# A change to a kernel

A Trainium2 kernel in raw Bass. Each change is traced through the code before it is run; then its result is given, and at the end why.

## The inputs

From the reference program:

~~~python
kernel_name = 'mk_gnn_resnorm_d4_gnn_r32_0bece4'
~~~

The reference program's inputs, by name, type and shape:

~~~text
x: float32 [50000, 96]
src: int32 [50000]
dst: int32 [50000]
edge_attr_96: float32 [50000, 96]
edge_weight: float32 [50000]
L0_gnn_W1: float32 [96, 96]
L0_gnn_W1_loop: float32 [96, 96]
L0_gnn_b1: float32 [96]
L0_gnn_W2: float32 [96, 96]
L0_gnn_W2_loop: float32 [96, 96]
L0_gnn_b2: float32 [96]
L1_gnn_Wq: float32 [96, 96]
L1_gnn_bq: float32 [96]
L1_gnn_Wk: float32 [96, 96]
L1_gnn_bk: float32 [96]
L1_gnn_We: float32 [96, 96]
L1_gnn_be: float32 [96]
L1_gnn_Wv: float32 [96, 96]
L1_gnn_bv: float32 [96]
L2_gnn_W1: float32 [96, 96]
L2_gnn_b1: float32 [96]
L2_gnn_W2: float32 [96, 96]
L2_gnn_b2: float32 [96]
~~~

## The kernel

This version passes the check below. Parts that the changes do not touch are left out, as marked.

~~~python
import math
from contextlib import ExitStack
import concourse.bass as bass
from concourse import mybir
F32 = mybir.dt.float32
I32 = mybir.dt.int32
BF16 = mybir.dt.bfloat16
ALU = mybir.AluOpType
ACT = mybir.ActivationFunctionType
AX = mybir.AxisListType
P = 128
T = 4
GR = P * T
EPS = 1e-5
FAR = 1 << 20
PAD = 1 << 16
SRC, DST, WEIGHT, END_DST, START_DST, SLOT, FIRST, INV_DEG, IS_END, HALF_INV = range(10)
NF = 10
# ... lines 19 to 25 stand in the diff
    "C": dict(weighted=1, end_kept=1, scanned=1, src_turned=1, edge_turned=1, edge_cols=1, e_done=1, e_cols=1,
              conv_done=1, summed=1, half=1, y1=1, ln1_dve=7, ln1_act=3),
    "D": dict(src_turned=1, own_turned=1, src_cols=1, filled=1, k_done=1, q_done=1, v_done=1, score=2,
              sum_done=1, exped=1, clipped=1, msg=1, scanned=1, z_scanned=1, z_guarded=1, attn=2, y_turned=1,
# ... lines 30 to 46 stand in the diff
class Step:
    def __init__(self, g, s, h, groups):
        self.g, self.s, self.h, self.groups = g, s, h, groups
        self.s2 = s % 2
    def back(self, n):
        if isinstance(self.g, int) and self.g < n:
            return None
        s = (self.s - n) % DEPTH
        return Step(self.g - n, s, self.h + (self.s - n - s) // DEPTH, self.groups)
# ... lines 56 to 63 left out
    def of(self, st, part=None):
        return self.sem, self.base + self.per * st.g + (self.per if part is None else part)
class DmaSignal:
    def __init__(self, sems, bases, per):
        self.sems, self.bases, self.per = sems, bases, per
    def of(self, st):
        return self.sems[st.s], self.bases[st.s] + 16 * self.per * (st.h + 1)
def ticks(eng, groups, delay, body):
    warm = -(-(delay + DEPTH) // DEPTH)
    def tick(n, u, j):
        def at(k):
            s = (u - k) % DEPTH
            g = n - k
            if isinstance(g, int) and not 0 <= g < groups:
                return None
            return Step(g, s, j + (u - k - s) // DEPTH, groups)
        body(at)
    for n in range(DEPTH * warm):
        tick(n, n % DEPTH, n // DEPTH)
    rounds = (groups - 1) // DEPTH
    assert rounds > warm
    with eng.Fori(warm, rounds) as j:
        for u in range(DEPTH):
            tick(DEPTH * j + u, u, j)
    for n in range(DEPTH * rounds, groups + delay):
        tick(n, n % DEPTH, n // DEPTH)
def gnn_kernel(nc, a, out):
    N, D = a["x"].shape
    E = a["src"].shape[0]
    NG = -(-E // GR)
    NG += NG % 2
    EP = NG * GR
    C = EP // P
    NLAST = N - (NG - 1) * GR
    ROW = 2 * (2 + D)
    X_PART, OWN_PART = slice(2, 2 + D), slice(2 + D, 2 + 2 * D)
# ... lines 100 to 121 left out
    x1_t = dram("x1_t", (2 * EP, D))
    x2_t = dram("x2_t", (2 * EP, D))
    x3_t = dram("x3_t", (2 * EP, D))
    mean_t = dram("mean_t", (EP + 1, D))
    def groups(t):
        return t.rearrange("(g p t) d -> g p (t d)", p=P, t=T)
    nodes_in = a["x"][0:(NG - 1) * GR, :]
    nodes_out = out[0:(NG - 1) * GR, :]
    with ExitStack() as ctx:
        def sb(name, shape, dt=F32):
            return ctx.enter_context(nc.sbuf_tensor(name, shape, dt))
        def sem(name):
            return ctx.enter_context(nc.semaphore(name))
        deep_rows = [sb(f"deep_rows{i}", [P, DEPTH, T, D]) for i in range(4)]
# ... lines 136 to 138 left out
        row_tiles = [sb(f"rows{i}", [P, 2, T, D]) for i in range(7)]
# ... lines 140 to 158 left out
        psum = [ctx.enter_context(nc.psum_tensor(f"bank{i}", [P, GR], F32)) for i in range(8)]
# ... lines 160 to 220 left out
        def settle(eng):
            eng.sem_inc(s_settled, 1)
# ... lines 223 to 235 left out
        def flat(tile):
            return tile.rearrange("p t d -> p (t d)")
# ... lines 238 to 253 left out
        def ln_stats(dve, sg, n, st, y):
            for t in range(T):
                last = dve.bn_stats(ln_tiles[n - 1][0][:, st.s2, t, :], y[:, t, :])
            last.then_inc(sg[f"ln{n}_dve"].sem, 1)
        def ln_aggr(dve, sg, n, st):
            stats, mv, _ = ln_tiles[n - 1]
            d, ac = sg[f"ln{n}_dve"], sg[f"ln{n}_act"]
            dve.wait_ge(*d.of(st, 1))
            if old := st.back(2):
                dve.wait_ge(*ac.of(old))
            settle(dve)
            for t in range(T):
                last = dve.bn_aggr(mv[:, st.s2, t, :], stats[:, st.s2, t, :])
            last.then_inc(d.sem, 1)
        def ln_root(act, sg, n, st):
            _, mv, sc = ln_tiles[n - 1]
            d, ac = sg[f"ln{n}_dve"], sg[f"ln{n}_act"]
            act.wait_ge(*d.of(st, 2))
            act.activation(sc[:, st.s2, 1, :], mv[:, st.s2, :, 1], ACT.Ln, bias=eps_col[:, 0:1]).then_inc(ac.sem, 1)
            act.wait_ge(*ac.of(st, 1))
            act.activation(sc[:, st.s2, 2, :], sc[:, st.s2, 1, :], ACT.Exp, scale=-0.5).then_inc(ac.sem, 1)
        def ln_newton(dve, sg, n, st, i, mask=None):
            _, mv, sc = ln_tiles[n - 1]
            d, ac = sg[f"ln{n}_dve"], sg[f"ln{n}_act"]
            r0, t1, t2, r, nb = (sc[:, st.s2, k, :] for k in (2, 3, 4, 5, 6))
            if i == 0:
                dve.wait_ge(*ac.of(st, 2))
                dve.scalar_tensor_tensor(t1, mv[:, st.s2, :, 1], EPS, r0, ALU.add, ALU.mult).then_inc(d.sem, 1)
            elif i == 1:
                dve.wait_ge(*d.of(st, 3))
                dve.scalar_tensor_tensor(t2, t1, -0.5, r0, ALU.mult, ALU.mult).then_inc(d.sem, 1)
            elif i == 2:
                dve.wait_ge(*d.of(st, 4))
                dve.scalar_tensor_tensor(r, t2, 1.5, r0, ALU.add, ALU.mult).then_inc(d.sem, 1)
                if mask is not None:
                    dve.wait_ge(*d.of(st, 5))
                    dve.tensor_tensor(r, r, mask, ALU.mult).then_inc(d.sem, 1)
            elif ac.per == 3:
                dve.wait_ge(*d.of(st, d.per - 1))
                dve.scalar_tensor_tensor(nb, mv[:, st.s2, :, 0], -1.0, r, ALU.mult, ALU.mult).then_inc(d.sem, 1)
        def ln_apply_dve(dve, sg, n, st, y, result):
            _, mv, sc = ln_tiles[n - 1]
            dve.wait_ge(*sg[f"ln{n}_dve"].of(st, 5))
            settle(dve)
            for t in range(T):
                last = dve.tensor_scalar(result[:, t, :], y[:, t, :], mv[:, st.s2, t, 0:1],
                                         sc[:, st.s2, 5, t:t + 1], ALU.subtract, ALU.mult)
            last.then_inc(sg[f"ln{n}_dve"].sem, 1)
        def ln_apply_act(act, sg, n, st, y, result):
            _, _, sc = ln_tiles[n - 1]
            act.wait_ge(*sg[f"ln{n}_dve"].of(st))
            for t in range(T):
                last = act.activation(result[:, t, :], y[:, t, :], ACT.Identity,
                                      bias=sc[:, st.s2, 6, t:t + 1], scale=sc[:, st.s2, 5, t:t + 1])
            last.then_inc(sg[f"ln{n}_act"].sem, 1)
        @block.sync
        def _(sp):
# ... lines 311 to 365 left out
            def free(*signals_of_old):
                for sig, old in signals_of_old:
                    if old:
                        sp.wait_ge(*sig.of(old))
                        settle(sp)
            def load_meta(st, sig, g):
                sp.dma_start(meta[:, st.s, :, :], meta_g[g]).then_inc(sig.sems[st.s], 16)
            def load_flags(st, sig, table, g):
                sp.dma_start(flag[:, st.s, :], table[bass.ds(g * GR, GR)].unsqueeze(0).to_broadcast([D, GR]))\
                    .then_inc(sig.sems[st.s], 16)
            def save(st, sig, made, tile, table, g=None):
                sp.wait_ge(*made.of(st))
                settle(sp)
                sp.dma_start(groups(table)[st.g if g is None else g], tile).then_inc(sig.sems[st.s], 16)
            def load_rows(st, sig, tile, table, g):
                sp.dma_start(flat(tile[:, st.s]), groups(table)[g]).then_inc(sig.sems[st.s], 16)
            def load_source(st, sig, g):
                sp.dma_start(srcs[:, st.s, :, :], source_g[g]).then_inc(sig.sems[st.s], 16)
            def finish(sg, *names):
                for n in names:
                    for s in range(DEPTH):
                        sp.wait_ge(sg[n].sems[s], sg[n].bases[s] + 16 * sg[n].per * in_slot[s])
# ... lines 388 to 394 stand in the diff
                    load_meta(st, sg["meta_in"], st.g)
                if st := at(1):
                    old = st.back(DEPTH)
                    free((sg["node_stored"], old), (sg["y1"], old))
                    if isinstance(st.g, int) and st.g == NG - 1:
                        sp.dma_start(nodes[0:NLAST // T, st.s, :, X_PART],
                                     a["x"][(NG - 1) * GR:N, :].rearrange("(p t) d -> p t d", t=T))\
                            .then_inc(sg["x_in"].sems[st.s], 16)
                    else:
                        sp.dma_start(nodes[:, st.s, :, X_PART],
                                     nodes_in.rearrange("(g p t) d -> g p t d", p=P, t=T)[st.g])\
                            .then_inc(sg["x_in"].sems[st.s], 16)
                if st := at(3):
                    sp.wait_ge(*sg["own_part"].of(st))
                    settle(sp)
                    sp.dma_start(node_t[:, 2:ROW].rearrange("(g p t) d -> g p t d", p=P, t=T)[st.g],
                                 nodes[:, st.s, :, 2:ROW]).then_inc(sg["node_stored"].sems[st.s], 16)
# ... lines 412 to 424 stand in the diff
                    free((sb_["weighted"], old), (sb_["own_in"], old))
                    load_meta(st, sb_["meta_in"], st.g)
                if st := at(2):
# ... lines 428 to 435 stand in the diff
                    sp.dma_start(source_g[st.g], srcs[:, st.s, :, :]).then_inc(sb_["ids_stored"].sems[st.s], 16)
                    sp.wait_ge(*sb_["own_in"].of(st))
                    settle(sp)
                    sp.dma_start(x_own.rearrange("(g p t) d -> g p t d", p=P, t=T)[st.g],
# ... lines 440 to 460 stand in the diff
            def phase_c_from(edge_table):
                def phase_c(at):
                    if st := at(0):
                        free((sc["src_in"], st.back(DEPTH)))
                        load_source(st, sc["source_in"], st.g)
                    if st := at(2):
                        old = st.back(DEPTH)
                        free((sc["end_kept"], old))
                        load_meta(st, sc["meta_in"], st.g)
# ... lines 470 to 472 left out
                        elif isinstance(st.g, int) and st.g == NG - 1:
                            sp.dma_start(flat(ea[0:NLAST // T, st.s]),
                                         edge_table[(NG - 1) * GR:E, :].rearrange("(p t) d -> p (t d)", t=T))\
                                .then_inc(sc["edge_in"].sems[st.s], 16)
# ... lines 477 to 483 left out
                    if st := at(4):
                        sp.wait_ge(*sc["e_cols"].of(st))
                        settle(sp)
                        sp.dma_start(e_t[st.g], e_c[0:D, st.s2, :]).then_inc(sc["e_stored"].sems[st.s], 16)
# ... lines 488 to 499 left out
            def phase_d(at):
# ... lines 501 to 503 left out
                if st := at(2):
# ... lines 505 to 509 left out
                    sp.dma_start(e_c[0:D, st.s, :], e_t[g]).then_inc(sd["edge_in"].sems[st.s], 16)
# ... lines 511 to 516 left out
            def phase_e(at):
                if st := at(0):
                    free((se["src_in"], st.back(DEPTH)))
                    load_source(st, se["source_in"], NG - 1 - st.g)
                if st := at(2):
                    g = NG - 1 - st.g
                    old = st.back(DEPTH)
                    free((se["scanned"], old))
                    load_flags(st, se["meta_in"], flags_b, g)
                    free((se["y2"], old))
                    load_rows(st, se["x_in"], xo, x2_t, g)
# ... lines 528 to 533 stand in the diff
                    load_source(st, sf["source_in"], NG - 1 - st.g)
                if st := at(2):
                    g = NG - 1 - st.g
                    old = st.back(DEPTH)
# ... lines 538 to 545 stand in the diff
                if st := at(0):
                    free((sh["src_in"], st.back(DEPTH)))
                    load_source(st, sh["source_in"], NG - 1 - st.g)
                if st := at(2):
                    g = NG - 1 - st.g
                    old = st.back(DEPTH)
                    free((sh["scanned"], old))
                    load_flags(st, sh["meta_in"], flags_b, g)
# ... lines 554 to 560 left out
        def gather(pool, tile, table, index, sig, st):
            pool.indirect_dma_start(out=tile, out_offset=None, in_=table,
                                    in_offset=bass.IndirectOffsetOnAxis(ap=index, axis=0),
                                    bounds_check=table.shape[0] - 1, oob_is_err=False).then_inc(sig.sems[st.s], 16)
        def scatter(pool, table, index, tile, sig, st, scale=1):
            pool.indirect_dma_start(out=table, out_offset=bass.IndirectOffsetOnAxis(ap=index, axis=0), in_=tile,
                                    in_offset=None, bounds_check=scale * (N - 1), oob_is_err=False)\
                .then_inc(sig.sems[st.s], 16)
        @block.gpsimd
        def _(pool):
# ... lines 571 to 611 left out
            def phase_a(at):
# ... lines 613 to 621 left out
            def phase_b(at):
# ... lines 623 to 668 left out
            def results(s, at):
                if st := at(3):
                    pool.wait_ge(*s["ln1_act"].of(st))
# ... lines 672 to 682 left out
        def _(pe):
            pe.wait_ge(s_pads, 5)
            pe.wait_ge(s_prep, 5)
            pe.matmul(psum[0][:, 0:1], ones[:, :], small[:, 0:1], start=True, stop=True).then_inc(s_prep_pe, 1)
            pe.wait_ge(s_pool_const, 7)
            pe.wait_ge(s_prep, 16)
            pe.transpose(psum[1][0:1, 0:P], small[:, 2:3], ident[:, :]).then_inc(s_prep_pe, 1)
            pe.transpose(psum[2][0:1, 0:P], small[:, 3:4], ident[:, :]).then_inc(s_prep_pe, 1)
            pe.wait_ge(s_prep, 20)
            pe.matmul(psum[3][:, 0:1], row1[0:1, 2, :], ones[0:1, 0:1], start=True, stop=True).then_inc(s_prep_pe, 1)
            pe.matmul(psum[4][:, 0:1], row1[0:1, 3, :], ones[0:1, 0:1], start=True, stop=True).then_inc(s_prep_pe, 1)
            pe.wait_ge(s_weights, 16 * (len(w) + len(bias_of)))
            sg = signals("A")
            nodes = wide_rows
# ... lines 697 to 699 left out
            def phase_a(at):
# ... lines 701 to 706 left out
                if st := at(0):
                    pe.wait_ge(*sg["x_in"].of(st))
                    if old := st.back(2):
                        pe.wait_ge(*sg["x_cols"].of(old))
                    turn(pe, st.s2, nodes[:, st.s, :, X_PART]).then_inc(sg["x_turned"].sem, 1)
                if st := at(2):
                    pe.wait_ge(*sg["h_cols"].of(st))
                    if old := st.back(2):
                        pe.wait_ge(*sg["half"].of(old))
                    times(pe, 6 + st.s2, (h_c[:, st.s2], w["L0_gnn_W2_loop"][:, :]))\
                        .then_inc(sg["loop2_done"].sem, 1)
                if st := at(1):
                    pe.wait_ge(*sg["h_rows"].of(st))
                    if old := st.back(2):
                        pe.wait_ge(*sg["h_cols"].of(old))
# ... lines 722 to 729 stand in the diff
                if st := at(4):
                    pe.wait_ge(*sb_["h_cols"].of(st))
                    if old := st.back(1):
                        pe.wait_ge(*sb_["own_part"].of(old))
                    times(pe, 6, (h_c[:, st.s2], w["L0_gnn_W2_loop"][:, :])).then_inc(sb_["loop2_done"].sem, 1)
                if st := at(3):
                    pe.wait_ge(*sb_["conv_out"].of(st))
# ... lines 737 to 766 stand in the diff
            seg, ea_c, e_c = col_tiles[:3]
            pe.wait_ge(s_phase, 3)
            def phase_c(at):
                if st := at(2):
                    pe.wait_ge(*sc["scanned"].of(st))
                    if old := st.back(2):
                        pe.wait_ge(*sc["summed"].of(old))
                    times(pe, 6 + st.s2, (seg[0:D, st.s2], w["L0_gnn_W2"][:, :])).then_inc(sc["conv_done"].sem, 1)
                if st := at(1):
# ... lines 776 to 780 left out
                    if old := st.back(2):
                        pe.wait_ge(*sc["scanned"].of(old))
                    turn(pe, 2 + st.s2, xw[:, st.s2]).then_inc(sc["src_turned"].sem, 1)
# ... lines 784 to 794 left out
            def phase_d(at):
                if st := at(5):
# ... lines 797 to 804 left out
                    turn_back(pe, bank, y_c[0:D, st.s2]).then_inc(sd["y_turned"].sem, 1)
# ... lines 806 to 820 left out
                if st := at(0):
# ... lines 822 to 825 left out
                    pe.wait_ge(*sd["src_in"].of(st))
                    if old := st.back(1):
                        pe.wait_ge(*sd["src_cols"].of(old))
                    turn(pe, 0, xs[:, st.s]).then_inc(sd["src_turned"].sem, 1)
# ... lines 830 to 832 left out
            seg, rst, g_c = col_tiles[:3]
            pe.wait_ge(s_phase, 5)
            def phase_e(at):
                if st := at(2):
                    pe.wait_ge(*se["mlp_hidden"].of(st))
                    if old := st.back(2):
                        pe.wait_ge(*se["y2"].of(old))
                    times(pe, 6 + st.s2, (g_c[:, st.s2], w["L2_gnn_W2"][:, :])).then_inc(se["mlp2_done"].sem, 1)
                if st := at(0):
                    pe.wait_ge(*se["x_in"].of(st))
# ... lines 843 to 845 left out
                    pe.wait_ge(*se["src_in"].of(st))
                    turn(pe, st.s2, xs[:, st.s]).then_inc(se["src_turned"].sem, 1)
# ... lines 848 to 853 left out
            for phase, reader in (("F", "conv_out"), ("G", "y2")):
                s = signals(phase)
                xs, seg = deep_rows[0], col_tiles[0]
                pe.wait_ge(s_phase, PHASES.index(phase) + 1)
                def phase_fg(at):
                    if st := at(0):
                        pe.wait_ge(*s["src_in"].of(st))
                        if old := st.back(2):
                            pe.wait_ge(*s["scanned"].of(old))
                        turn(pe, st.s2, xs[:, st.s]).then_inc(s["src_turned"].sem, 1)
                    if st := at(1):
                        pe.wait_ge(*s["scanned"].of(st))
                        if old := st.back(2):
                            pe.wait_ge(*s[reader].of(old))
                        turn_back(pe, 2 + st.s2, seg[0:D, st.s2]).then_inc(s["y_turned"].sem, 1)
                ticks(pe, NG, 1, phase_fg)
        @block.scalar
        def _(act):
            act.preload_act_table_set("natural_log_exp_and_others")
            def store(st, sig, made, tile, table, g):
                act.wait_ge(*made.of(st))
# ... lines 875 to 881 stand in the diff
            def phase_a(at):
                if st := at(1):
                    act.wait_ge(*sg["loop1_done"].of(st))
                    act.activation(nodes[:, st.s, :, OWN_PART], rows_of(2 + st.s2), ACT.Copy)\
                        .then_inc(sg["own_part"].sem, 1)
                    if old := st.back(2):
                        act.wait_ge(*sg["h_turned"].of(old))
                        act.wait_ge(*sg["h_stored"].of(old))
                    act.activation(h[:, st.s2], rows_of(2 + st.s2), ACT.Relu).then_inc(sg["h_rows"].sem, 1)
                if st := at(0):
                    act.wait_ge(*sg["x_turned"].of(st))
                    if old := st.back(2):
                        act.wait_ge(*sg["loop1_done"].of(old))
                    act.activation(x_c[0:D, st.s2], psum[st.s2][0:D, :], ACT.Copy).then_inc(sg["x_cols"].sem, 1)
                if st := at(2):
                    act.wait_ge(*sg["loop2_done"].of(st))
                    if old := st.back(2):
# ... lines 899 to 921 stand in the diff
                if st := at(4):
                    act.wait_ge(*sb_["loop2_done"].of(st))
                    if old := st.back(2):
                        act.wait_ge(*sb_["own_part_stored"].of(old))
                    act.activation(own2[:, st.s2], rows_of(6), ACT.Copy).then_inc(sb_["own_part"].sem, 1)
                if st := at(3):
                    act.wait_ge(*sb_["h_turned"].of(st))
# ... lines 929 to 944 stand in the diff
                    if old := st.back(2):
# ... lines 946 to 964 stand in the diff
            act.wait_ge(s_phase, 3)
            def phase_c(at):
                if st := at(4):
                    if old := st.back(2):
                        act.wait_ge(*sc["x1_stored"].of(old))
                    ln_apply_act(act, sc, 1, st, y1[:, st.s2], x1[:, st.s2])
                if st := at(2):
                    act.wait_ge(*sc["summed"].of(st))
                    if old := st.back(2):
                        act.wait_ge(*sc["y1"].of(old))
                    act.activation(half[:, st.s2], hsum[:, st.s2], ACT.Relu, scale=0.5).then_inc(sc["half"].sem, 1)
# ... lines 976 to 991 left out
            x2, y_r = row_tiles[:2]
# ... lines 993 to 995 left out
            def phase_d(at):
                if st := at(8):
                    store(st, sd["x1_stored"], sd["ln1_act"], flat(x2[:, st.s2]), x2_t, NG - 1 - st.g)
                if st := at(3):
# ... lines 1000 to 1003 left out
                    act.activation(ex_c[0:D, st.s2], psum[5][0:D, :], ACT.Exp).then_inc(sd["exped"].sem, 1)
                if st := at(7):
                    if old := st.back(2):
                        act.wait_ge(*sd["x1_stored"].of(old))
# ... lines 1008 to 1016 left out
                if st := at(0):
                    act.wait_ge(*sd["src_turned"].of(st))
                    if old := st.back(DEPTH):
                        act.wait_ge(*sd["v_done"].of(old))
                    act.activation(xs_c[0:D, st.s], psum[0][0:D, :], ACT.Copy).then_inc(sd["src_cols"].sem, 1)
            ticks(act, NG, 8, phase_d)
            se = signals("E")
            y2, x3 = row_tiles[:2]
            seg, rst, g_c = col_tiles[:3]
            act.wait_ge(s_phase, 5)
            def phase_e(at):
                if st := at(5):
                    store(st, se["x1_stored"], se["ln1_act"], flat(x3[:, st.s2]), x3_t, NG - 1 - st.g)
                if st := at(4):
                    if old := st.back(2):
                        act.wait_ge(*se["x1_stored"].of(old))
                    ln_apply_act(act, se, 1, st, y2[:, st.s2], x3[:, st.s2])
                if st := at(3):
                    ln_root(act, se, 1, st)
                if st := at(1):
                    act.wait_ge(*se["mlp1_done"].of(st))
                    if old := st.back(2):
                        act.wait_ge(*se["mlp2_done"].of(old))
                    act.activation(g_c[0:D, st.s2], psum[4 + st.s2][0:D, :], ACT.Relu)\
# ... lines 1041 to 1047 stand in the diff
                    store(st, sf["x1_stored"], sf["conv_out"], flat(mean[:, st.s2]), mean_t[0:EP, :],
                          NG - 1 - st.g)
                if st := at(1):
                    act.wait_ge(*sf["y_turned"].of(st))
                    if old := st.back(2):
                        act.wait_ge(*sf["x1_stored"].of(old))
                    for t in range(T):
# ... lines 1055 to 1060 stand in the diff
            act.wait_ge(s_phase, 7)
            def phase_g(at):
                if st := at(2):
                    ln_root(act, sh, 1, st)
                    if old := st.back(2):
                        act.wait_ge(*sh["ids_out"].of(old))
                    ln_apply_act(act, sh, 1, st, y2[:, st.s2], res[:, st.s2])
            ticks(act, NG, 2, phase_g)
        @block.vector
        def _(dve):
# ... lines 1071 to 1180 left out
            def weigh(s, st, rows, result):
                dve.wait_ge(*s["src_in"].of(st))
                if old := st.back(2):
                    dve.wait_ge(*s["src_turned"].of(old))
                weight = f32(meta[:, st.s, :, WEIGHT:WEIGHT + 1]).to_broadcast([P, T, D])
                dve.tensor_tensor(result[:, st.s2], rows, weight, ALU.mult).then_inc(s["weighted"].sem, 1)
            def scan(s, st, name, result, slot, data, backward, used=None):
                order = backwards if backward else (lambda ap: ap)
                carry = 0 if backward else GR - 1
                initial = 0.0
                if old := st.back(1):
                    dve.wait_ge(*s[name].of(old))
                    initial = result[0:D, slot(old), carry:carry + 1]
                if used:
                    dve.wait_ge(*used)
                dve.tensor_tensor_scan(order(result[0:D, slot(st), :]), order(flag[:, st.s, :]), order(data),
                                       initial=initial, op0=ALU.mult, op1=ALU.add).then_inc(s[name].sem, 1)
            def s2(st):
                return st.s2
            def mix(s, st, own, half, y):
                dve.wait_ge(*s["half"].of(st))
                if old := st.back(2):
                    dve.wait_ge(*(s["ln1_dve"] if s["ln1_act"].per == 2 else s["ln1_act"]).of(old))
                dve.scalar_tensor_tensor(y[:, st.s2], own, 1.5, half[:, st.s2], ALU.mult, ALU.add)\
# ... lines 1205 to 1266 stand in the diff
                    dve.wait_ge(*sb_["flags_in"].of(st))
                    old = st.back(2)
                    scan(sb_, st, "scanned", seg, s2, psum[1][0:D, :], False, old and sb_["conv_done"].of(old))
                if st := at(0):
                    q = sb_["ids_made"]
                    dve.wait_ge(*sb_["meta_in"].of(st))
                    weigh(sb_, st, src_rows[:, st.s, :, X_PART], xw)
                    if old := st.back(DEPTH):
                        dve.wait_ge(*sb_["ids_stored"].of(old))
                    places = src_rows[:, st.s, :, 0:2].bitcast(I32)
# ... lines 1277 to 1283 stand in the diff
            dve.wait_ge(s_phase, 3)
            def phase_c(at):
                if st := at(3):
                    mix(sc, st, x[:, st.s], half, y1)
                if st := at(4):
                    for i in range(4):
                        ln_newton(dve, sc, 1, st, i, end_mask[:, st.s, :])
                if st := at(2):
                    dve.wait_ge(*sc["conv_done"].of(st))
                    dve.wait_ge(*sc["x_in"].of(st))
                    if old := st.back(2):
                        dve.wait_ge(*sc["half"].of(old))
                    dve.tensor_tensor(hsum[:, st.s2], rows_of(6 + st.s2), own2[:, st.s], ALU.add)\
                        .then_inc(sc["summed"].sem, 1)
                if st := at(3):
                    dve.wait_ge(*sc["y1"].of(st))
# ... lines 1300 to 1302 left out
                if st := at(1):
                    dve.wait_ge(*sc["src_turned"].of(st))
# ... lines 1305 to 1307 left out
                if st := at(0):
                    dve.wait_ge(*sc["meta_in"].of(st))
                    weigh(sc, st, hs[:, st.s], xw)
                    if old := st.back(DEPTH):
                        dve.wait_ge(*sc["ln1_dve"].of(old))
# ... lines 1313 to 1319 left out
            def phase_d(at):
                norm, last, sums, score, fill = at(7), at(6), at(3), at(2), at(1)
                if st := last:
                    q = sd["divided"]
                    bank = 6 + st.s2
                    dve.wait_ge(*sd["y_turned"].of(st))
# ... lines 1326 to 1328 left out
                if st := fill:
                    dve.wait_ge(*sd["meta_in"].of(st))
# ... lines 1331 to 1388 left out
            y2, x3 = row_tiles[:2]
            seg, rst, g_c = col_tiles[:3]
            dve.wait_ge(s_phase, 5)
            def phase_e(at):
                if st := at(3):
                    dve.wait_ge(*se["mlp2_done"].of(st))
                    if old := st.back(2):
                        dve.wait_ge(*se["ln1_act"].of(old))
                    dve.tensor_tensor(y2[:, st.s2], rows_of(6 + st.s2), xo[:, st.s], ALU.add)\
                        .then_inc(se["y2"].sem, 1)
# ... lines 1399 to 1401 left out
                if st := at(1):
                    dve.wait_ge(*se["meta_in"].of(st))
                    dve.wait_ge(*se["src_turned"].of(st))
# ... lines 1405 to 1409 left out
                if st := at(3):
                    dve.wait_ge(*se["y2"].of(st))
                    ln_stats(dve, se, 1, st, y2[:, st.s2])
                if st := at(1):
                    dve.wait_ge(*se["scanned"].of(st))
                    if old := st.back(2):
                        dve.wait_ge(*se["mlp1_done"].of(old))
                    dve.tensor_tensor(rst[0:D, st.s2], psum[2 + st.s2][0:D, :], seg[0:D, st.s2], ALU.add)\
                        .then_inc(se["rst"].sem, 1)
                if st := at(3):
                    ln_aggr(dve, se, 1, st)
            ticks(dve, NG, 4, phase_e)
# ... lines 1422 to 1433 stand in the diff
            dve.wait_ge(s_phase, 7)
            def phase_g(at):
                if st := at(2):
                    dve.wait_ge(*sh["y_turned"].of(st))
                    dve.wait_ge(*sh["index_in"].of(st))
                    if old := st.back(2):
                        dve.wait_ge(*sh["ln1_act"].of(old))
                    dve.wait_ge(*sh["x_in"].of(st))
                    dve.scalar_tensor_tensor(t1[:, st.s2], mo[:, st.s], 0.5, xo[:, st.s], ALU.mult, ALU.add)\
                        .then_inc(sh["y1"].sem, 1)
                    dve.wait_ge(*sh["y1"].of(st))
# ... lines 1445 to 1448 left out
                    last.then_inc(sh["y2"].sem, 1)
                    dve.wait_ge(*sh["y2"].of(st))
                    ln_stats(dve, sh, 1, st, y2[:, st.s2])
                    ln_aggr(dve, sh, 1, st)
                if st := at(0):
                    dve.wait_ge(*sh["meta_in"].of(st))
                    dve.wait_ge(*sh["src_turned"].of(st))
# ... lines 1456 to 1480 left out
~~~

## The check

Each version is built for the chip and then run in the instruction-level simulator with its race detector on. The run must end, and the outputs must be finite and agree with the reference within bounds. A version can fail by a data race, a semaphore race, a deadlock, NaN or inf, wrong values, a read of memory that it has not written, or a refusal by the build. The simulator fills memory that was never written with NaN and refuses most reads of bytes that still belong to an earlier tile. The race detector takes semaphore waits and drains, with what follows from them, as order. Queue order serves between TensorE's matmuls and transposes, except in the row-tile case below; on another engine it does not order a compute instruction's write after an earlier compute instruction's read, whatever the distance. It also counts as data races, when nothing orders them, two engines on one PSUM bank and 32-partition quadrant, reads included; two matmuls from different row tiles of one tiling mode into one bank and quadrant; and two Pool instructions in which different Q7 cores both read or both write the same 16 partitions, the cores being counted from each operand's start partition. A wait on an engine's compute instruction covers its earlier compute instructions. Most reads of SBUF or PSUM bytes last written under another tensor's name are refused, padding included.

## Change 1, to the kernel above

~~~diff
--- before.py
+++ after.py
@@ -19,7 +19,7 @@
 DEPTH = 4
 ENGINE_SIGNALS = {
     "A": dict(x_turned=1, x_cols=1, loop1_done=1, own_part=1, h_rows=1, h_turned=1, h_cols=1, loop2_done=1,
-              half=1, y1=1, ln1_dve=6, ln1_act=2, ln2_dve=6, ln2_act=3),
+              half=1, y1=1, ln1_dve=6, ln1_act=2),
     "B": dict(weighted=1, ids_made=2, scanned=1, src_turned=1, conv_done=1, summed=1, conv_out=1, h_turned=1,
               h_cols=1, loop2_done=1, own_part=1, x2_turned=1, x2_cols=1, mlp1_done=1, mlp_hidden=1,
               mlp2_done=1, y2=1, ln2_dve=6, ln2_act=3, ln1_dve=6, ln1_act=3),
@@ -30,17 +30,17 @@
               divided=3, ln1_dve=6, ln1_act=3),
     "E": dict(src_turned=1, own_turned=1, scanned=1, rst=1, mlp1_done=1, mlp_hidden=1, mlp2_done=1,
               y2=1, ln1_dve=6, ln1_act=3),
-    "F": dict(src_turned=1, scanned=1, y_turned=1, conv_out=1),
+    "F": dict(src_turned=1, scanned=1, y_turned=1, conv_out=1, ln1_dve=6, ln1_act=3),
     "G": dict(src_turned=1, scanned=1, y_turned=1, y1=1, y2=1, ln1_dve=6, ln1_act=3),
 }
 DMA_SIGNALS = {
-    "A": dict(meta_in=1, x_in=1, ids_out=4, node_stored=1, h_stored=1, x1_stored=1, x2_stored=1),
+    "A": dict(meta_in=1, x_in=1, ids_out=4, node_stored=1, h_stored=1, x1_stored=1),
     "B": dict(meta_in=1, flags_in=1, x_in=1, src_in=4, own_in=4, own_out=1, conv_stored=1, own_part_stored=1,
-              x2_stored=1, ids_stored=1, x1_stored=1),
+              x2_stored=1, x3_stored=1, ids_stored=1),
     "C": dict(source_in=1, meta_in=1, flags_in=1, x_in=2, edge_in=1, src_in=4, e_stored=1, x1_stored=1),
     "D": dict(source_in=1, meta_in=1, x_in=1, edge_in=1, src_in=4, x1_stored=1),
     "E": dict(source_in=1, meta_in=1, x_in=1, src_in=4, x1_stored=1),
-    "F": dict(source_in=1, meta_in=2, src_in=4, x1_stored=1),
+    "F": dict(source_in=1, meta_in=2, x_in=1, src_in=4, x1_stored=1, result_stored=1),
     "G": dict(source_in=1, meta_in=1, index_in=1, x_in=2, src_in=4, ids_out=4),
 }
 PHASES = "ABCDEFG"
@@ -388,7 +388,7 @@
                 sp.sem_inc(s_phase, 1)
             sg = signals("A")
             nodes = wide_rows
-            half, h, y1, x1, x2 = row_tiles[:5]
+            half, h, y1, x1 = row_tiles[:4]
             def phase_a(at):
                 if st := at(0):
                     free((sg["ids_out"], st.back(DEPTH)))
@@ -412,13 +412,11 @@
                     save(st, sg["h_stored"], sg["h_rows"], flat(h[:, st.s2]), h_t, NG + st.g)
                 if st := at(5):
                     save(st, sg["x1_stored"], sg["ln1_dve"], flat(x1[:, st.s2]), x1_t, NG + st.g)
-                if st := at(6):
-                    save(st, sg["x2_stored"], sg["ln2_act"], flat(x2[:, st.s2]), x2_t, NG + st.g)
-            ticks(sp, NG, 6, phase_a)
-            finish(sg, "node_stored", "h_stored", "x1_stored", "x2_stored", "ids_out")
+            ticks(sp, NG, 5, phase_a)
+            finish(sg, "node_stored", "h_stored", "x1_stored", "ids_out")
             sb_ = signals("B")
-            x2 = deep_rows[0]
-            xw, hsum, h, y2, x3, res, own2 = row_tiles
+            x1, x2 = deep_rows[:2]
+            xw, hsum, h, y2, x3, own2 = row_tiles[:6]
             def phase_b(at):
                 if st := at(0):
                     old = st.back(DEPTH)
@@ -428,8 +426,8 @@
                     old = st.back(DEPTH)
                     free((sb_["scanned"], old))
                     load_flags(st, sb_["flags_in"], flags_f, st.g)
-                    free((sb_["y2"], old))
-                    load_rows(st, sb_["x_in"], x2, x2_t, NG + st.g)
+                    free((sb_["ln1_act"], old))
+                    load_rows(st, sb_["x_in"], x1, x1_t, NG + st.g)
                 if st := at(3):
                     sp.wait_ge(*sb_["ids_made"].of(st))
                     settle(sp)
@@ -440,21 +438,13 @@
                                  wide_rows[:, st.s, :, X_PART]).then_inc(sb_["own_out"].sems[st.s], 16)
                 if st := at(4):
                     save(st, sb_["conv_stored"], sb_["conv_out"], flat(h[:, st.s2]), h_t)
-                if st := at(5):
-                    save(st, sb_["x2_stored"], sb_["ln2_act"], flat(x3[:, st.s2]), x3_t, NG + st.g)
+                    save(st, sb_["x2_stored"], sb_["ln1_act"], flat(x2[:, st.s]), x2_t, NG + st.g)
                 if st := at(6):
                     save(st, sb_["own_part_stored"], sb_["own_part"], flat(own2[:, st.s2]), own_part)
-                if st := at(7):
-                    sp.wait_ge(*sb_["ln1_act"].of(st))
-                    settle(sp)
-                    if isinstance(st.g, int) and st.g == NG - 1:
-                        sp.dma_start(out[(NG - 1) * GR:N, :].rearrange("(p t) d -> p (t d)", t=T),
-                                     flat(res[0:NLAST // T, st.s2])).then_inc(sb_["x1_stored"].sems[st.s], 16)
-                    else:
-                        sp.dma_start(groups(nodes_out)[st.g], flat(res[:, st.s2]))\
-                            .then_inc(sb_["x1_stored"].sems[st.s], 16)
-            ticks(sp, NG, 7, phase_b)
-            finish(sb_, "own_out", "conv_stored", "own_part_stored", "x2_stored", "ids_stored", "x1_stored")
+                if st := at(8):
+                    save(st, sb_["x3_stored"], sb_["ln2_act"], flat(x3[:, st.s2]), x3_t, NG + st.g)
+            ticks(sp, NG, 8, phase_b)
+            finish(sb_, "own_out", "conv_stored", "own_part_stored", "x2_stored", "x3_stored", "ids_stored")
             sc = signals("C")
             hs, own2, x, ea = deep_rows
             x1, e_c = row_tiles[4], col_tiles[2]
@@ -528,6 +518,7 @@
             ticks(sp, NG, 2, phase_e)
             finish(se, "x1_stored")
             sf = signals("F")
+            x3, res = deep_rows[1], row_tiles[1]
             def phase_f(at):
                 if st := at(0):
                     free((sf["src_in"], st.back(DEPTH)))
@@ -538,8 +529,19 @@
                     free((sf["scanned"], old), (sf["conv_out"], old))
                     load_flags(st, sf["meta_in"], flags_b, g)
                     load_meta(st, sf["meta_in"], g)
-            ticks(sp, NG, 2, phase_f)
-            finish(sf, "x1_stored")
+                    free((sf["ln1_act"], old))
+                    load_rows(st, sf["x_in"], x3, x3_t, NG + st.g)
+                if st := at(4):
+                    sp.wait_ge(*sf["ln1_act"].of(st))
+                    settle(sp)
+                    if isinstance(st.g, int) and st.g == NG - 1:
+                        sp.dma_start(out[(NG - 1) * GR:N, :].rearrange("(p t) d -> p (t d)", t=T),
+                                     flat(res[0:NLAST // T, st.s2])).then_inc(sf["result_stored"].sems[st.s], 16)
+                    else:
+                        sp.dma_start(groups(nodes_out)[st.g], flat(res[:, st.s2]))\
+                            .then_inc(sf["result_stored"].sems[st.s], 16)
+            ticks(sp, NG, 4, phase_f)
+            finish(sf, "x1_stored", "result_stored")
             sh = signals("G")
             xs, xo, mo = deep_rows[:3]
             def phase_g(at):
@@ -722,8 +724,8 @@
                     turn(pe, 4 + st.s2, h[:, st.s2]).then_inc(sg["h_turned"].sem, 1)
             ticks(pe, NG, 2, phase_a)
             sb_ = signals("B")
-            xw, hsum, h, y2, x3, res, own2 = row_tiles
-            x2 = deep_rows[0]
+            xw, hsum, h, y2, x3, own2 = row_tiles[:6]
+            x2 = deep_rows[1]
             seg, x2_c, g_c, h_c = col_tiles[:4]
             pe.wait_ge(s_phase, 2)
             def phase_b(at):
@@ -737,30 +739,32 @@
                     if old := st.back(1):
                         pe.wait_ge(*sb_["h_cols"].of(old))
                     turn(pe, 5, h[:, st.s2]).then_inc(sb_["h_turned"].sem, 1)
-                if st := at(2):
+                if st := at(5):
                     pe.wait_ge(*sb_["mlp_hidden"].of(st))
                     if old := st.back(1):
                         pe.wait_ge(*sb_["y2"].of(old))
                     times(pe, 4, (g_c[:, st.s2], w["L2_gnn_W2"][:, :])).then_inc(sb_["mlp2_done"].sem, 1)
+                if st := at(2):
                     pe.wait_ge(*sb_["scanned"].of(st))
                     if old := st.back(1):
                         pe.wait_ge(*sb_["summed"].of(old))
                     times(pe, 3, (seg[0:D, st.s2], w["L0_gnn_W1"][:, :])).then_inc(sb_["conv_done"].sem, 1)
-                if st := at(1):
+                if st := at(4):
                     pe.wait_ge(*sb_["x2_cols"].of(st))
                     if old := st.back(1):
                         pe.wait_ge(*sb_["mlp_hidden"].of(old))
                     times_cols(pe, 2, x2_c[:, st.s2], w["L2_gnn_W1"][:, :]).then_inc(sb_["mlp1_done"].sem, 1)
+                if st := at(1):
                     pe.wait_ge(*sb_["weighted"].of(st))
                     if old := st.back(1):
                         pe.wait_ge(*sb_["scanned"].of(old))
                     turn(pe, 1, xw[:, st.s2]).then_inc(sb_["src_turned"].sem, 1)
-                if st := at(0):
-                    pe.wait_ge(*sb_["x_in"].of(st))
+                if st := at(3):
+                    pe.wait_ge(*sb_["ln1_act"].of(st))
                     if old := st.back(1):
                         pe.wait_ge(*sb_["x2_cols"].of(old))
                     turn(pe, 0, x2[:, st.s]).then_inc(sb_["x2_turned"].sem, 1)
-            ticks(pe, NG, 4, phase_b)
+            ticks(pe, NG, 5, phase_b)
             sc = signals("C")
             ea = deep_rows[3]
             xw = row_tiles[0]
@@ -875,7 +879,7 @@
                 act.dma_start(groups(table)[g], tile).then_inc(sig.sems[st.s], 16)
             sg = signals("A")
             nodes = wide_rows
-            half, h, y1, x1, x2 = row_tiles[:5]
+            half, h, y1, x1 = row_tiles[:4]
             x_c, h_c = col_tiles[:2]
             act.wait_ge(s_phase, 1)
             act.wait_ge(s_pads, 5)
@@ -899,23 +903,18 @@
                         act.wait_ge(*sg["y1"].of(old))
                     act.activation(half[:, st.s2], rows_of(6 + st.s2), ACT.Relu, scale=0.5)\
                         .then_inc(sg["half"].sem, 1)
-                if st := at(4):
-                    if old := st.back(2):
-                        act.wait_ge(*sg["x2_stored"].of(old))
-                    ln_apply_act(act, sg, 2, st, x1[:, st.s2], x2[:, st.s2])
                 if st := at(1):
                     act.wait_ge(*sg["h_turned"].of(st))
                     if old := st.back(2):
                         act.wait_ge(*sg["loop2_done"].of(old))
                     act.activation(h_c[0:D, st.s2], psum[4 + st.s2][0:D, :], ACT.Copy)\
                         .then_inc(sg["h_cols"].sem, 1)
-                if st := at(3):
-                    ln_root(act, sg, 2, st)
                 if st := at(2):
                     ln_root(act, sg, 1, st)
-            ticks(act, NG, 4, phase_a)
+            ticks(act, NG, 2, phase_a)
             sb_ = signals("B")
-            xw, hsum, h, y2, x3, res, own2 = row_tiles
+            x1, x2 = deep_rows[:2]
+            xw, hsum, h, y2, x3, own2 = row_tiles[:6]
             seg, x2_c, g_c, h_c = col_tiles[:4]
             act.wait_ge(s_phase, 2)
             def phase_b(at):
@@ -929,16 +928,16 @@
                     if old := st.back(2):
                         act.wait_ge(*sb_["loop2_done"].of(old))
                     act.activation(h_c[0:D, st.s2], psum[5][0:D, :], ACT.Copy).then_inc(sb_["h_cols"].sem, 1)
-                if st := at(5):
-                    if old := st.back(2):
-                        act.wait_ge(*sb_["x1_stored"].of(old))
-                    ln_apply_act(act, sb_, 1, st, x3[:, st.s2], res[:, st.s2])
-                if st := at(3):
-                    if old := st.back(2):
-                        act.wait_ge(*sb_["ln1_act"].of(old))
+                if st := at(2):
+                    if old := st.back(DEPTH):
                         act.wait_ge(*sb_["x2_stored"].of(old))
+                        act.wait_ge(*sb_["y2"].of(old))
+                    ln_apply_act(act, sb_, 1, st, x1[:, st.s], x2[:, st.s])
+                if st := at(6):
+                    if old := st.back(2):
+                        act.wait_ge(*sb_["x3_stored"].of(old))
                     ln_apply_act(act, sb_, 2, st, y2[:, st.s2], x3[:, st.s2])
-                if st := at(4):
+                if st := at(1):
                     ln_root(act, sb_, 1, st)
                 if st := at(2):
                     act.wait_ge(*sb_["summed"].of(st))
@@ -946,19 +945,19 @@
                         act.wait_ge(*sb_["h_turned"].of(old))
                         act.wait_ge(*sb_["conv_stored"].of(old))
                     act.activation(h[:, st.s2], hsum[:, st.s2], ACT.Relu).then_inc(sb_["conv_out"].sem, 1)
-                if st := at(1):
+                if st := at(4):
                     act.wait_ge(*sb_["mlp1_done"].of(st))
                     if old := st.back(2):
                         act.wait_ge(*sb_["mlp2_done"].of(old))
                     act.activation(g_c[0:D, st.s2], psum[2][0:D, :], ACT.Relu).then_inc(sb_["mlp_hidden"].sem, 1)
-                if st := at(0):
+                if st := at(3):
                     act.wait_ge(*sb_["x2_turned"].of(st))
                     if old := st.back(2):
                         act.wait_ge(*sb_["mlp1_done"].of(old))
                     act.activation(x2_c[0:D, st.s2], psum[0][0:D, :], ACT.Copy).then_inc(sb_["x2_cols"].sem, 1)
-                if st := at(2):
+                if st := at(5):
                     ln_root(act, sb_, 2, st)
-            ticks(act, NG, 5, phase_b)
+            ticks(act, NG, 6, phase_b)
             sc = signals("C")
             xw, hsum, half, y1, x1 = row_tiles[:5]
             seg, ea_c, e_c = col_tiles[:3]
@@ -1041,7 +1040,8 @@
                         .then_inc(se["mlp_hidden"].sem, 1)
             ticks(act, NG, 5, phase_e)
             sf = signals("F")
-            mean = row_tiles[0]
+            mean, res = row_tiles[:2]
+            x3 = deep_rows[1]
             act.wait_ge(s_phase, 6)
             def phase_f(at):
                 if st := at(2):
@@ -1055,6 +1055,11 @@
                         last = act.activation(mean[:, st.s2, t, :], rows_of(2 + st.s2)[:, t, :], ACT.Copy,
                                               scale=f32(meta[:, st.s, t, INV_DEG:INV_DEG + 1]))
                     last.then_inc(sf["conv_out"].sem, 1)
+                    if old := st.back(2):
+                        act.wait_ge(*sf["result_stored"].of(old))
+                    ln_apply_act(act, sf, 1, st, x3[:, st.s], res[:, st.s2])
+                if st := at(0):
+                    ln_root(act, sf, 1, st)
             ticks(act, NG, 2, phase_f)
             sh = signals("G")
             t1, y2, res = row_tiles[:3]
@@ -1205,62 +1210,58 @@
                     .then_inc(s["y1"].sem, 1)
             sg = signals("A")
             nodes = wide_rows
-            half, h, y1, x1, x2 = row_tiles[:5]
+            half, h, y1, x1 = row_tiles[:4]
             dve.wait_ge(s_phase, 1)
             def phase_a(at):
-                for i in range(4):
-                    if st := at(4):
-                        ln_newton(dve, sg, 2, st, i)
-                    if st := at(3):
+                if st := at(3):
+                    ln_newton(dve, sg, 1, st, 0)
+                if st := at(2):
+                    mix(sg, st, nodes[:, st.s, :, X_PART], half, y1)
+                if st := at(3):
+                    for i in (1, 2):
                         ln_newton(dve, sg, 1, st, i)
                 if st := at(3):
                     if old := st.back(2):
                         dve.wait_ge(*sg["x1_stored"].of(old))
-                        dve.wait_ge(*sg["ln2_act"].of(old))
                     ln_apply_dve(dve, sg, 1, st, y1[:, st.s2], x1[:, st.s2])
-                if st := at(2):
-                    mix(sg, st, nodes[:, st.s, :, X_PART], half, y1)
-                if st := at(3):
-                    dve.wait_ge(*sg["ln1_dve"].of(st))
-                    ln_stats(dve, sg, 2, st, x1[:, st.s2])
                 if st := at(2):
                     dve.wait_ge(*sg["y1"].of(st))
                     ln_stats(dve, sg, 1, st, y1[:, st.s2])
-                if st := at(3):
-                    ln_aggr(dve, sg, 2, st)
                 if st := at(2):
                     ln_aggr(dve, sg, 1, st)
-            ticks(dve, NG, 4, phase_a)
+            ticks(dve, NG, 3, phase_a)
             sb_ = signals("B")
-            xw, hsum, h, y2, x3, res, own2 = row_tiles
-            x2 = deep_rows[0]
+            x1, x2 = deep_rows[:2]
+            xw, hsum, h, y2, x3, own2 = row_tiles[:6]
             seg = col_tiles[0]
             dve.wait_ge(s_phase, 2)
             def phase_b(at):
                 for i in range(4):
-                    if st := at(3):
+                    if st := at(2):
+                        ln_newton(dve, sb_, 1, st, i)
+                    if st := at(6):
                         ln_newton(dve, sb_, 2, st, i)
-                    if st := at(5):
-                        ln_newton(dve, sb_, 1, st, i)
-                if st := at(4):
-                    dve.wait_ge(*sb_["ln2_act"].of(st))
-                    ln_stats(dve, sb_, 1, st, x3[:, st.s2])
-                if st := at(2):
+                if st := at(1):
+                    dve.wait_ge(*sb_["x_in"].of(st))
+                    ln_stats(dve, sb_, 1, st, x1[:, st.s])
+                if st := at(5):
                     dve.wait_ge(*sb_["mlp2_done"].of(st))
                     if old := st.back(2):
                         dve.wait_ge(*sb_["ln2_act"].of(old))
                     dve.tensor_tensor(y2[:, st.s2], rows_of(4), x2[:, st.s], ALU.add).then_inc(sb_["y2"].sem, 1)
-                if st := at(4):
+                if st := at(1):
                     ln_aggr(dve, sb_, 1, st)
-                if st := at(2):
+                if st := at(5):
                     dve.wait_ge(*sb_["y2"].of(st))
                     ln_stats(dve, sb_, 2, st, y2[:, st.s2])
+                if st := at(2):
                     dve.wait_ge(*sb_["own_in"].of(st))
                     dve.wait_ge(*sb_["conv_done"].of(st))
                     if old := st.back(2):
                         dve.wait_ge(*sb_["conv_out"].of(old))
                     dve.tensor_tensor(hsum[:, st.s2], rows_of(3), wide_rows[:, st.s, :, OWN_PART], ALU.add)\
                         .then_inc(sb_["summed"].sem, 1)
+                if st := at(5):
                     ln_aggr(dve, sb_, 2, st)
                 if st := at(1):
                     dve.wait_ge(*sb_["src_turned"].of(st))
@@ -1277,7 +1278,7 @@
                     dve.tensor_copy(srcs[:, st.s, :, 0:2], places).then_inc(q.sem, 1)
                     dve.tensor_scalar(srcs[:, st.s, :, 2:4], places[:, :, 1:2].to_broadcast([P, T, 2]),
                                       float(EP), None, ALU.min).then_inc(q.sem, 1)
-            ticks(dve, NG, 5, phase_b)
+            ticks(dve, NG, 6, phase_b)
             sc = signals("C")
             hs, own2, x, ea = deep_rows
             xw, hsum, half, y1, x1 = row_tiles[:5]
@@ -1422,12 +1423,18 @@
             sf = signals("F")
             dve.wait_ge(s_phase, 6)
             def phase_f(at):
-                st = at(0)
-                dve.wait_ge(*sf["meta_in"].of(st))
-                dve.wait_ge(*sf["src_turned"].of(st))
-                old = st.back(2)
-                scan(sf, st, "scanned", seg, s2, psum[st.s2][0:D, :], True, old and sf["y_turned"].of(old))
-            ticks(dve, NG, 0, phase_f)
+                if st := at(1):
+                    for i in range(4):
+                        ln_newton(dve, sf, 1, st, i)
+                if st := at(0):
+                    dve.wait_ge(*sf["meta_in"].of(st))
+                    dve.wait_ge(*sf["src_turned"].of(st))
+                    old = st.back(2)
+                    scan(sf, st, "scanned", seg, s2, psum[st.s2][0:D, :], True, old and sf["y_turned"].of(old))
+                    dve.wait_ge(*sf["x_in"].of(st))
+                    ln_stats(dve, sf, 1, st, deep_rows[1][:, st.s])
+                    ln_aggr(dve, sf, 1, st)
+            ticks(dve, NG, 1, phase_f)
             sh = signals("G")
             xs, xo, mo = deep_rows[:3]
             t1, y2, res = row_tiles[:3]
~~~

### Trace

1. Hunks in the diff's order.
 - Signal tables: A loses ln2 and `x2_stored`. B swaps `x1_stored` for `x3_stored`. F gains `ln1_dve=6, ln1_act=3, x_in=1, result_stored=1`.
 - SP A: no x2 save, delay 5. SP B: loads x1 from `x1_t[NG+g]` into `deep_rows[0]`, saves x2 (`deep_rows[1]`) at(4) and x3 at(8), no output store.
 - SP F: loads `x3_t[NG+g]` into `deep_rows[1]`, stores `res` (`row_tiles[1]`) to out at(4).
 - PE B: mlp2 at(5), mlp1 at(4), x2 turn at(3), same banks 4, 2, 0.
 - ACT A: ln2 removed. ACT B: ln1 apply at(2), ln1 root at(1), ln2 apply at(6), root at(5), mlp copies at(4) and at(3). ACT F: ln1 root at(0), apply at(1).
 - DVE A: one norm. DVE B: ln1 at(1)/(2), y2 and ln2 at(5)/(6). DVE F: stats and aggr at(0), newton at(1).
 - `own2` in B moves from `row_tiles[6]` to `[5]`.

2. Dataflow. Formerly A made x1 and x2, and B made x3 and the output. Now A makes x1, B computes x2=LN(x1), y2=mlp(x2)+x2, x3=LN(y2), and F computes LN(x3). The arithmetic is unchanged. `x2_t` and `x3_t` are still written at `NG + st.g`, so phases C to E see the same tables.

3. Does an increment of a later group overtake an earlier one? The counts are base+6g+part. In A, group g does stats and aggr in tick g+2 (1, 2). Tick g+3 does newton 0, 1, 2 (3, 4, 5) and the apply (6, from `.of(st, 5)`) before the stats of g+1. In B, ln1 stats and aggr run in tick g+1, and newton runs at the head of tick g+2, giving 3 to 6 with `nb`. ln2 does the same at g+5 and g+6. In F the at(1) block precedes at(0). On ACT, B issues ln1 apply at(2) before root at(1), ln2 apply at(6) before root at(5), and F apply before root. Each count is unambiguous: B needs 1, 2 and 3 on `ln_act`, A only 1 and 2.

4. Are A's tiles safe with the removed waits? `ln2_act` protected x1 while ACT read it, and that reader is gone. `x1_stored.of(old)` remains for the DMA. `mix` selects `ln1_dve` because `ln1_act` has per 2. For group 2 it waits for group 0's sixth increment, made in tick 3, while mix 2 runs in tick 4. The y1 slot is therefore free. `ln_aggr` waits on the old root for mv, and its wait on `d.of(st, 1)` covers the old apply's reads.

5. x1 in B. SP loads slot g%4 after `ln1_act` of g-4. ACT's apply waited for `ln1_dve.of(st)`, which follows DVE's `bn_stats`, so both readers are covered. DVE waits `x_in`; ACT gets the data through that chain. The bytes were stored by A under `x1_stored`, which `finish` waits for before phase 2.

6. x2 in B. ACT writes `x2[:, st.s]` after `x2_stored` and `y2` of g-4. PE's turn is earlier in PE's order than mlp2, on which y2 waited, so PE's read is covered too. PE waits `ln1_act.of(st)`. DVE's y2 add no longer waits `x_in`, but `mlp2_done` follows `mlp1_done`, `x2_cols`, `x2_turned` and that `ln1_act` wait. Group 4 reuses slot 0 in ACT tick 6, and y2 of group 0 comes in DVE tick 5.

7. The other tiles. y2 has two slots and waits `ln2_act` of g-2. x3 waits `x3_stored` of g-2. `x2_c` waits `mlp1_done`, `g_c` waits `mlp2_done`. Banks 0, 2 and 4 are rewritten after `x2_cols`, `mlp_hidden` and `y2` of g-1 respectively. Different tick offsets leave those closures intact.

8. Can B deadlock? Take tick t=20.
 - DVE: newton ln1 (18) needs ACT's root of tick 19. Newton ln2 (14) needs root2 of tick 19. Stats (19) need `x_in`, issued in SP tick 21.
 - SP up to there needs in tick 20, among others, `ids_made(17)`, `conv_out(16)`, `ln1_act(16)`, `own_part(14)`, `ln2_act(12)`. ACT produces the last four in tick 18. In tick 21 before the load it needs, among others, `scanned(15)` and `ln1_act(15)`. All are earlier.
 - DVE y2 (15) needs PE tick 20, whose `mlp_hidden(15)` is ACT tick 19 and whose `conv_out(17)` is ACT tick 19.
 - ACT tick 19 apply2 (13) needs `x3_stored(11)` from SP tick 19, and SP tick 19 needs ACT only through tick 17.
 - ACT tick 20 `x2_cols(17)` needs PE's turn of tick 20, which needs `ln1_act(17)` from ACT tick 19.
 Every dependency goes to an earlier tick or earlier place. The first trips use the same order with `back` returning None. The tail drains up to delay 8.

9. Loop shape. SP B has delay 8, warm=ceil(12/4)=3, so `rounds > 3`, as phase D with delay 8 already demands. At n=12, at(8) gives g=4, so `back(4)` is a valid group inside the loop.

10. F. SP's load into slot g%4 waits `ln1_act` of g-4. With t=20, ACT apply (19) waits `result_stored(17)` from SP tick 21. Before it SP needs `ln1_act(15)`, `conv_out(15)` and then `ln1_act(17)`, made in ACT tick 18. DVE aggr (20) waits `ln1_act(18)`, made in tick 19, and `x_in(20)` from SP tick 22. SP tick 22 loads before its own at(4), and tick 21's at(4) needs only 17. No cycle appears.

11. Does E's use of `x3_t` meet F's load? E writes groups 0 to NG-1, F loads NG to 2NG-1, all written by B at(8) and covered by `x3_stored` in `finish`. `deep_rows[1]` and `row_tiles[1]` change use only across phase boundaries. F's finish waits `result_stored`.

12. Output order. `ids_out` exists only in A and G, so result scatters are G's. `results` waits G's `ln1_act`, and ACT passes phase 7 only after F's finish. The store of base rows thus still precedes the overwrites. The last group stores `res[0:NLAST // T]`.

13. Semaphores and operands. Two new DMA names add eight semaphores. The code of `signals` is left out; it already serves other names that skip phases. All new ops repeat existing SBUF and PSUM forms. Pool's phase B and F code is left out; `deep_rows[1]` there cannot be checked.

14. Forecast: no fault is found. The riskiest new access is ACT's overwrite of x2 in `deep_rows[1]` while DVE and PE still use it; `act.wait_ge(*sb_["y2"].of(old))` closes it. The version should pass.

Verdict before the run: it passes the check (chance of passing: 88 in 100).

### Result

The version passed the check.

## Why change 1 passed

A near version failed with a data race:

~~~text
RaceCondition: Single-core race (core 0)
READ(rows3) without proper synchronization with prior op WRITE(rows3) which is DVE instruction #81, but this READ is only synchronized with DVE instructions through #80. The current op is SDMA packets on HWDGE queue of SP (qSPDynamicHW) engines 0,1,2,3,4,5,6,7,8,9,10,11,12,13,14,15 (#50 on engine 0).
[cut]
~~~

From that version to this one:

~~~diff
--- before.py
+++ after.py
@@ -1221,11 +1221,11 @@
                     for i in (1, 2):
                         ln_newton(dve, sg, 1, st, i)
+                if st := at(3):
+                    if old := st.back(2):
+                        dve.wait_ge(*sg["x1_stored"].of(old))
+                    ln_apply_dve(dve, sg, 1, st, y1[:, st.s2], x1[:, st.s2])
                 if st := at(2):
                     dve.wait_ge(*sg["y1"].of(st))
                     ln_stats(dve, sg, 1, st, y1[:, st.s2])
-                if st := at(3):
-                    if old := st.back(2):
-                        dve.wait_ge(*sg["x1_stored"].of(old))
-                    ln_apply_dve(dve, sg, 1, st, y1[:, st.s2], x1[:, st.s2])
                 if st := at(2):
                     ln_aggr(dve, sg, 1, st)
~~~

The easiest place to break is the count of `ln1_dve` in phase A. SP stores x1 (`rows3`: `row_tiles[3]` is x1 in phase A, and the tiles are named `rows{i}`) after `ln1_dve.of(st)`, which is base + 6g + 6. A count says only how many increments came, so the sixth must be the apply's.

In this version newton gives 3, 4 and 5 for group g, then `ln_apply_dve(dve, sg, 1, st, y1[:, st.s2], x1[:, st.s2])` gives 6. Only then does `ln_stats` of g+1 give 7, which is that group's first.

The near version put `ln_stats` of g+1 before the apply. Its increment became the sixth, so SP's wait could be met while the apply had not written x1. The message says this: the SP queue's READ of `rows3` is ordered only through DVE #80, and the WRITE is #81. Likely #80 is the stats instruction and #81 belongs to the apply; the message names neither. `settle(sp)` cannot help, because the count waited for was already reached.

The rule comes from the code's counting (`base + per * g + part`) and from the check's statement that a wait on an engine's compute instruction covers its earlier compute instructions. The passing simulator run settles nothing about the chip; not run there.

The trace in hindsight. The forecast was right. Step 3 decided it: the apply is the sixth increment "before the stats of g+1", the very order that the near version lacked. Step 14 ranked another access, the x2 overwrite, as riskiest.

Step 6, "no longer waits `x_in`", is false: the printed y2 block waited only `mlp2_done` and the old `ln2_act` before the change too.

Step 8, "Every dependency goes to an earlier tick or earlier place", is false: DVE tick 20 needs `x_in(19)` from SP tick 21, as the step itself says. SP's needs up to that load are older, so no cycle follows.

Step 13's eight semaphores rest on left-out code, and step 12 partly on the left-out Pool code. The pass settles those doubts for the simulator only.

To carry over. When several groups in flight share one counting semaphore, and blocks that increment it are moved or removed, recount the issue order within one tick. For data that a compute instruction wrote, make the instruction giving the awaited value that one, a later compute instruction of its engine, or one issued behind a wait or drain that covers the write.
